# A change to a kernel

A Trainium2 kernel in Tile for eight cores. Each change is traced through the code before it is run; then its result is given, and at the end why.

## The inputs

From the reference program:

~~~python
kernel_name = 'mk_decoder_postln_d1_seqx_r8_6158b8'
~~~

The reference program's inputs, by name, type and shape, before any split over the cores:

~~~text
x: bfloat16 [32, 64, 128]
ctx_1024: bfloat16 [32, 64, 128]
L0_attn_in_proj_w: bfloat16 [384, 128]
L0_attn_in_proj_b: bfloat16 [384]
L0_attn_out_proj_w: bfloat16 [128, 128]
L0_attn_out_proj_b: bfloat16 [128]
L0_xattn_Wq: bfloat16 [128, 128]
L0_xattn_bq: bfloat16 [128]
L0_xattn_Wk: bfloat16 [128, 128]
L0_xattn_bk: bfloat16 [128]
L0_xattn_Wv: bfloat16 [128, 128]
L0_xattn_bv: bfloat16 [128]
L0_xattn_Wo: bfloat16 [128, 128]
L0_xattn_bo: bfloat16 [128]
L0_ffn_sW1: bfloat16 [1, 128, 512]
L0_ffn_sb1: bfloat16 [1, 512]
L0_ffn_sW2: bfloat16 [1, 512, 128]
L0_ffn_sb2: bfloat16 [1, 128]
L0_ffn_rW1: bfloat16 [15, 128, 256]
L0_ffn_rb1: bfloat16 [15, 256]
L0_ffn_rW2: bfloat16 [15, 256, 128]
L0_ffn_rb2: bfloat16 [15, 128]
L0_ffn_gW: bfloat16 [128, 15]
L0_ffn_gb: bfloat16 [15]
~~~

## The kernel

This version passes the check below.

~~~python
from concourse import mybir
import numpy as np
import ml_dtypes
AF = mybir.ActivationFunctionType
ALU = mybir.AluOpType
AX = mybir.AxisListType
BF = mybir.dt.bfloat16
F32 = mybir.dt.float32
EPS = 1e-5
def input_shard_spec():
    ax = ("core_a", "core_b", "hbm")
    return {"x": (None, ax, None), "ctx_1024": (ax, None, None)}
def _consts():
    p = np.arange(128)
    ident = np.eye(128)
    maskq = ((p[:, None] % 32) // 8 == np.arange(4)[None, :]).astype(np.float64)
    sel = np.zeros((128, 8, 32))
    for g in range(4):
        for b in range(8):
            sel[32 * g + b, b, :] = -1.0
    res = np.eye(128)
    res[0:127, 127] = -1.0
    res[127, :] = 0.0
    parts = [ident, maskq, -ident, sel.reshape(128, 256), res, 2.0 * res]
    return np.concatenate(parts, axis=1).astype(ml_dtypes.bfloat16)
def kernel(tc, ins, outs):
    with tc.manual_schedule():
        _body(tc, ins, outs)
def _body(tc, ins, outs):
    nc = tc.nc
    out = outs[0]
    V, A, G, SP = nc.vector, nc.scalar, nc.gpsimd, nc.sync
    def mm(o, l, r, start=True, stop=True, tp=None):
        return nc.tensor.matmul(o, lhsT=l, rhs=r, start=start, stop=stop, skip_group_check=True, tile_position=tp)
    T = nc.tensor.transpose
    cd = nc.inline_tensor(_consts(), name="kconsts")
    with tc.sbuf_pool(name="sb", bufs=1) as pool, tc.psum_pool(name="ps", bufs=1) as pp:
        def sb(name, shape, dt=BF):
            return pool.tile(shape, dt, name=name)
        def ps(name, shape, bank, dt=F32):
            return pp.tile(shape, dt, name=name, offset=2048 * bank)
        xs = sb("xs", [128, 2, 128])
        xv = ins["x"].rearrange("s (t b) e -> t b s e", t=2)
        ct = sb("ct", [128, 516])
        ws = sb("ws", [128, 3, 128])
        inb = sb("inb", [1, 384])
        cs = sb("cs", [128, 2, 128])
        wos = sb("wos", [128, 128])
        wx = sb("wx", [128, 2, 128])
        NW = 512 + 3840
        W = sb("W", [128, NW + 144])
        Wb = sb("Wb", [128, NW + 144])
        bxt = sb("bxt", [16, 4, 32])
        bv = sb("bv", [1, 128])
        wop = sb("wop", [128, 2, 8, 128])
        vxb = sb("vxb", [128, 2, 16, 2, 32])
        res = sb("res", [128, 2, 128])
        ob = sb("ob", [1, 128])
        rb2 = sb("rb2", [15, 128])
        w2s = sb("w2s", [128, 4, 128])
        w2r = sb("w2r", [128, 15, 2, 128])
        SP.dma_start(out=ws[:], in_=ins["L0_attn_in_proj_w"].rearrange("(k p) i -> p k i", p=128))
        A.dma_start(out=ct[:, 0:132], in_=cd[:, 0:132])
        A.dma_start(out=xs[:, 0, :], in_=xv[0])
        SP.dma_start(out=xs[:, 1, :], in_=xv[1])
        A.preload_act_table_set("natural_log_exp_and_others")
        SP.dma_start(out=inb[:], in_=ins["L0_attn_in_proj_b"][:].unsqueeze(0))
        SP.dma_start(out=ct[:, 132:516], in_=cd[:, 132:516])
        SP.dma_start(out=wos[:], in_=ins["L0_attn_out_proj_w"][:, :])
        SP.dma_start(out=cs[:], in_=ins["ctx_1024"].rearrange("n t e -> (n t) e").rearrange("(t p) e -> p t e", p=128))
        for i, k in enumerate(("k", "v")):
            SP.dma_start(out=wx[:, i, :], in_=ins["L0_xattn_W" + k][:, :])
        SP.dma_start(out=W[0:127, NW + 16:NW + 144], in_=ins["L0_xattn_Wq"][0:127, :])
        SP.dma_start(out=Wb[0:127, NW + 16:NW + 144], in_=ins["L0_xattn_Wq"][127:128, :].to_broadcast([127, 128]))
        SP.dma_start(out=W[0:127, 0:512], in_=ins["L0_ffn_sW1"][0, 0:127, :])
        SP.dma_start(out=Wb[0:127, 0:512], in_=ins["L0_ffn_sW1"][0, 127:128, :].to_broadcast([127, 512]))
        for e0, e1 in ((0, 7), (7, 15)):
            c = slice(512 + 256 * e0, 512 + 256 * e1)
            n = e1 - e0
            SP.dma_start(out=W[0:127, c].rearrange("d (e f) -> d e f", e=n),
                         in_=ins["L0_ffn_rW1"][e0:e1, 0:127, :].rearrange("e d f -> d e f"))
            SP.dma_start(out=Wb[0:127, c].rearrange("d (e f) -> d e f", e=n),
                         in_=ins["L0_ffn_rW1"][e0:e1, 127:128, :].rearrange("e d f -> d e f").to_broadcast([127, n, 256]))
        SP.dma_start(out=w2s[:], in_=ins["L0_ffn_sW2"][0].rearrange("(p k) d -> p k d", k=4))
        SP.dma_start(out=w2r[:], in_=ins["L0_ffn_rW2"].rearrange("e (p j) d -> p e j d", j=2))
        ones = sb("ones", [1, 256])
        V.memset(ones[:], 1.0)
        epst = sb("epst", [128, 1], F32)
        V.memset(epst[:], EPS)
        mhalf = sb("mhalf", [128, 1], F32)
        V.memset(mhalf[:], -0.5)
        nm = sb("nm", [128, 4, 32])
        V.memset(nm[:], 0.0)
        vX = sb("vX", [128, 2, 4, 4, 4, 9])
        V.memset(vX[:].rearrange("p a q h b c -> p (a q h b c)"), 0.0)
        for b4 in range(4):
            V.memset(vX[32 * b4:32 * b4 + 32, :, :, :, b4, 8:9].rearrange("p a q h c -> p (a q h) c"), 1.0)
        x1n = sb("x1n", [128, 2, 128])
        V.memset(x1n[:, :, 127:128], 1.0)
        x2n = [sb(f"x2n{p}", [128, 128]) for p in range(2)]
        for p in range(2):
            V.memset(x2n[p][:, 127:128], 1.0)
        V.memset(bxt[:], 0.0)
        wqp = sb("wqp", [128, 16, 32])
        G.memset(wqp[:], 0.0)
        V.memset(wop[:], 0.0)
        V.memset(vxb[:], 0.0)
        G.dma_start(out=ob[:], in_=ins["L0_attn_out_proj_b"][:].unsqueeze(0))
        G.dma_start(out=W[127:128, NW + 16:NW + 144], in_=ins["L0_xattn_bq"][:].unsqueeze(0))
        G.dma_start(out=Wb[127:128, NW + 16:NW + 144], in_=cd[127:128, 516:644])
        G.dma_start(out=bv[:], in_=ins["L0_xattn_bv"][:].unsqueeze(0))
        G.dma_start(out=bxt[:, :, 0:8], in_=ins["L0_xattn_bk"].rearrange("(c d) -> c d", d=8).unsqueeze(1).to_broadcast([16, 4, 8]))
        G.dma_start(out=res[0:127], in_=cd[0:127, 516:772].rearrange("p (a c) -> p a c", a=2))
        G.dma_start(out=res[127:128, 0, :], in_=ins["L0_xattn_bo"][:].unsqueeze(0))
        G.dma_start(out=res[127:128, 1, :], in_=ins["L0_ffn_sb2"][:, :])
        wo2 = ins["L0_xattn_Wo"].rearrange("(g c d) e -> g d c e", g=2, c=8)
        for g in range(2):
            for n2 in range(2):
                r = 64 * g + 32 * n2
                G.dma_start(out=wop[r:r + 8, n2, :, :], in_=wo2[g])
        G.dma_start(out=W[0:127, NW:NW + 15], in_=ins["L0_ffn_gW"][0:127, :])
        G.dma_start(out=Wb[0:127, NW:NW + 15], in_=ins["L0_ffn_gW"][127:128, :].to_broadcast([127, 15]))
        G.dma_start(out=W[127:128, NW:NW + 15], in_=ins["L0_ffn_gb"][:].unsqueeze(0))
        G.dma_start(out=W[127:128, 0:512], in_=ins["L0_ffn_sb1"][:, :])
        G.dma_start(out=W[127:128, 512:NW], in_=ins["L0_ffn_rb1"].rearrange("e f -> (e f)").unsqueeze(0))
        G.dma_start(out=rb2[:], in_=ins["L0_ffn_rb2"][:, :])
        def fold(a, b):
            V.tensor_tensor(W[0:127, a:b], W[0:127, a:b], Wb[0:127, a:b], ALU.subtract)
        ident = ct[:, 0:128]
        maskq = ct[:, 128:132]
        negi = ct[:, 132:260]
        sel = ct[:, 260:516]
        maskf = sb("maskf", [128, 4], F32)
        V.tensor_copy(maskf[:], maskq)
        xT = sb("xT", [128, 256])
        for t in range(2):
            pxT = ps(f"pxT{t}", [128, 128], 4 if t == 0 else 2, BF)
            T(pxT[:], xs[:, t, :], ident)
            V.tensor_copy(xT[:, 128 * t:128 * t + 128], pxT[:])
        pwT = ps("pwT", [128, 2, 128], 5, BF)
        pwV = ps("pwV", [128, 128], 3, BF)
        for k in range(2):
            T(pwT[:, k, :], ws[:, k, :], ident)
        T(pwV[:], ws[:, 2, :], ident)
        wT = sb("wT", [128, 3, 128])
        A.copy(wT[:, 0:2], pwT[:])
        V.tensor_copy(wT[:, 2], pwV[:])
        pQ = [ps(f"pQ{k}", [128, 256], 6 - k) for k in range(2)]
        pK = ps("pK", [128, 256], 7)
        pV = ps("pV", [128, 2, 128], 4)
        for t_, c in ((pQ[0], 0), (pQ[1], 0), (pK, 1)):
            mm(t_[:], inb[:, 128 * c:128 * c + 128], ones[:, 0:256], stop=False)
        for t_, c in ((pQ[0], 0), (pQ[1], 0), (pK, 1)):
            mm(t_[:], wT[:, c, :], xT[:], start=False)
        for bh in range(2):
            mm(pV[:, bh, :], ones[:, 0:128], inb[:, 256:384], start=(bh == 0), stop=False)
        for bh in range(2):
            mm(pV[:, bh, :], xT[:, 128 * bh:128 * bh + 128], wT[:, 2, :], start=False)
        kT = sb("kT", [128, 8, 32])
        qbd = sb("qbd", [128, 8, 4, 32])
        pQv = [t_[:].rearrange("p (b s) -> p b s", b=8) for t_ in pQ]
        qv = V.tensor_tensor(qbd[:, :, 0:2].rearrange("p b h s -> p h b s"),
                             pQv[0].unsqueeze(1).to_broadcast([128, 2, 8, 32]),
                             maskq[:, 0:2].unsqueeze(2).unsqueeze(3).to_broadcast([128, 2, 8, 32]), ALU.mult)
        for h in (2, 3):
            qa = A.activation(qbd[:, :, h], pQv[1], AF.Copy, scale=maskf[:, h:h + 1])
            tc.declare_no_dep(qa.ins, qv.ins, reason="disjoint heads")
        V.tensor_copy(kT[:].rearrange("p b s -> p (b s)"), pK[:])
        for b4 in range(4):
            r = slice(32 * b4, 32 * b4 + 32)
            A.copy(vX[r, :, :, :, b4, 0:8].rearrange("p a q h d -> p (a q h) d"), pV[r].rearrange("p a (g d) -> p (a g) d", d=8))
        pcT = ps("pcT", [128, 256], 3, BF)
        for t in range(2):
            T(pcT[:, 128 * t:128 * t + 128], cs[:, t, :], ident)
        cT = sb("cT", [128, 256])
        V.tensor_copy(cT[:], pcT[:])
        wop_perm = sb("wosp", [128, 4, 4, 8])
        V.tensor_copy(wop_perm[:], wos[:].rearrange("o (hq h d) -> o h hq d", hq=4, h=4))
        S1a = ps("S1a", [128, 4, 512], 0)
        for hq in range(4):
            r = slice(32 * hq, 32 * hq + 32)
            for b in range(8):
                mm(S1a[:, hq, 32 * b:32 * b + 32], qbd[r, b].rearrange("p h s -> p (h s)"), kT[r, b, :], tp=(32 * hq, 0))
        poW = ps("poW", [128, 128], 5, BF)
        T(poW[:], wop_perm[:].rearrange("o h q d -> o (h q d)"), ident)
        owT = sb("owT", [128, 128])
        A.copy(owT[:], poW[:])
        pVr = ps("pVr", [128, 2, 128], 6)
        for p in range(2):
            mm(pVr[:, p, :], cT[:, 128 * p:128 * p + 128], wx[:, 1, :], start=(p == 0), stop=False)
            mm(pVr[:, p, :], ones[:, 0:128], bv[:], start=False)
        vr = sb("vr", [128, 2, 128])
        A.copy(vr[:], pVr[:])
        vd = nc.dram_tensor("vscratch", [256, 128], BF)
        SP.dma_start(out=vd[:, :].rearrange("(p t) e -> t p e", p=2), in_=vr[:])
        vd4 = vd[:, :].rearrange("(p n h r) (c d) -> p n r c h d", p=2, n=2, h=16, c=16)
        for n2 in range(2):
            for p in range(2):
                for r4 in range(4):
                    SP.dma_start(out=vxb[64 * n2 + r4:64 * n2 + 64:4, p, :, n2, 0:8], in_=vd4[p, n2, r4])
        for a in range(2):
            V.tensor_reduce(nm[:, 2 * a:2 * a + 2, 0:8],
                            S1a[:, 2 * a:2 * a + 2, 0:256].rearrange("p q (b k) -> p q b k", k=32), AX.X, ALU.max)
        pnT = ps("pnT", [128, 128], 7, BF)
        T(pnT[:], nm[:].rearrange("p q b -> p (q b)"), ident)
        nmT = sb("nmT", [128, 128])
        V.tensor_copy(nmT[:], pnT[:])
        S1b = S1a[:, :, 256:512]
        for hq in range(4):
            r = slice(32 * hq, 32 * hq + 32)
            for bh in range(2):
                for b4 in range(4):
                    b = 4 * bh + b4
                    mm(S1b[32 * b4:32 * b4 + 32, hq, 128 * bh:128 * bh + 128], kT[r, b, :],
                       qbd[r, b].rearrange("p h s -> p (h s)"), start=(bh == 0), stop=False, tp=(32 * hq, 32 * b4))
        pT = sb("pT", [128, 4, 256])
        for hq in range(4):
            r = slice(32 * hq, 32 * hq + 32)
            for bh in range(2):
                mm(S1b[:, hq, 128 * bh:128 * bh + 128], sel[r, 128 * bh:128 * bh + 128], nmT[r, :],
                   start=False, tp=(32 * hq, 0))
        for a in range(2):
            A.activation(pT[:, 2 * a:2 * a + 2, :], S1a[:, 2 * a:2 * a + 2, 256:512], AF.Exp, scale=8.0 ** -0.5)
        V.tensor_tensor(wqp[:, :, 0:8], W[:, NW + 16:NW + 144].rearrange("e (c d) -> e c d", d=8),
                        Wb[:, NW + 16:NW + 144].rearrange("e (c d) -> e c d", d=8), ALU.subtract)
        fold(0, 2304)
        A1 = ps("A1", [128, 2, 4, 4, 9], 6)
        for hq in range(4):
            for bh in range(2):
                for h in range(4):
                    mm(A1[32 * h:32 * h + 32, bh, hq], pT[:, hq, 128 * bh + 32 * h:128 * bh + 32 * h + 32],
                       vX[:, bh, hq, h], tp=(0, 32 * h))
        pY = [ps(f"pY{t}", [128, 128], 4 + t) for t in range(2)]
        for t in range(2):
            mm(pY[t][:], xT[:, 128 * t:128 * t + 128], ident, stop=False)
            mm(pY[t][:], ones[:, 0:128], ob[:], start=False, stop=False)
        rc = sb("rc", [128, 2, 4, 4], F32)
        V.reciprocal(rc[:], A1[:, :, :, :, 8])
        om = sb("om", [128, 2, 4, 4, 8])
        oT = sb("oT", [128, 2, 128])
        for t in range(2):
            V.tensor_tensor(om[:, t].rearrange("p b q d -> p q b d"), A1[:, t, :, :, 0:8],
                            rc[:, t].unsqueeze(3).to_broadcast([128, 4, 4, 8]), ALU.mult)
            V.transpose(oT[:, t, :], om[:, t].rearrange("p b q d -> p (b q d)"))
            mm(pY[t][:], oT[:, t, :], owT[:], start=False)
        def heads8(pt, wsrc, src, m=8):
            for c in range(16):
                for j in range(4):
                    mm(pt[32 * j:32 * j + m, c, :], wsrc[:, m * c:m * c + m], src(j),
                       start=(m == 32 and c % 8 == 0), tp=(0, 32 * j))
        cTv = cT[:].rearrange("e (n hh j r) -> e n hh j r", n=4, hh=4, j=4)
        csrc = lambda j: cTv[:, :, :, j, :].rearrange("e n hh r -> e (n hh) r")
        pKx = ps("pKx", [128, 16, 64], 2)
        for k in range(2):
            mm(pKx[:, 8 * k:8 * k + 8, :], bxt[:].rearrange("c j d -> c (j d)"),
               ct[0:16, 8 * k:8 * k + 8].unsqueeze(2).to_broadcast([16, 8, 64]), stop=False)
        st = sb("l1s", [128, 2, 6], F32)
        mv = sb("l1m", [128, 2, 2], F32)
        rs = sb("l1r", [128, 2], F32)
        for t in range(2):
            V.bn_stats(st[:, t, :], pY[t][:])
            V.bn_aggr(mv[:, t, :], st[:, t, :])
            A.activation(rs[:, t:t + 1], mv[:, t, 1:2], AF.Ln, bias=epst[:])
            A.activation(rs[:, t:t + 1], rs[:, t:t + 1], AF.Exp, scale=-0.5)
        x1s = sb("x1s", [128, 256])
        x1sv = x1s[:].rearrange("e (s b) -> e b s", b=8)
        px1 = [ps(f"px1{t}", [128, 128], 7 * t, BF) for t in range(2)]
        for t in range(2):
            V.tensor_scalar(x1n[:, t, 0:127], pY[t][:, 0:127], mv[:, t, 0:1], rs[:, t:t + 1], ALU.subtract, ALU.mult)
            T(px1[t][:], x1n[:, t, :], ident)
            cp = A.copy if t == 0 else V.tensor_copy
            cp(x1sv[:, 4 * t:4 * t + 4, :], px1[t][:].rearrange("e (b s) -> e b s", b=4))
        x1r = sb("x1r", [128, 8, 32])
        with tc.collective(replica_groups=[list(range(8))], shared_outs=[x1r[:]], sems=1) as cc:
            cc.remote_dma_broadcast_einops(x1r[:], x1s[:], remote_sem=cc.sems[0], rearrange="R p (S c) -> S p R c")
            cc.wait_inc(cc.sems[0], 16, acquire=[x1r[:]])
        heads8(pKx, wx[:, 0], csrc)
        def pm(t):
            return t.rearrange("p c (g r) -> p c g r", r=4)
        kx = sb("kx", [128, 16, 16, 4])
        qx = sb("qx", [128, 16, 16, 4])
        A.copy(kx[:].rearrange("p g c r -> p c g r"), pm(pKx[:]))
        fold(2304, NW + 15)
        x1tok = sb("x1tok", [128, 4, 8, 8])
        G.tensor_copy(x1tok[:], x1r[:].rearrange("e R (n b) -> e n R b", n=4))
        x1v = x1r[:].rearrange("e (hh jl) (n jh r) -> e hh jl n jh r", jl=2, n=4, jh=2)
        pQx = ps("pQx", [128, 16, 64], 4)
        heads8(pQx, wqp[:].rearrange("e c d -> e (c d)"),
               lambda j: x1v[:, :, j // 2, :, j % 2, :].rearrange("e hh n r -> e n hh r"), m=32)
        qd = qx[:].rearrange("p g c r -> p c g r")
        A.copy(qd[:, :, 0:8], pm(pQx[:])[:, :, 0:8])
        V.tensor_copy(qd[:, :, 8:16], pm(pQx[:])[:, :, 8:16])
        kxv = kx[:].rearrange("p (n hh) c r -> p n hh (c r)", n=4)
        qxv = qx[:].rearrange("p (n hh) c r -> p n hh (c r)", n=4)
        S2 = [ps(f"S2{p}", [128, 4, 512], 4 * p) for p in range(2)]
        S2v = [S2[p][:, :, 0:256].rearrange("p j (h t) -> p j h t", h=4) for p in range(2)]
        E = [sb(f"E{p}", [128, 4, 4, 64]) for p in range(2)]
        En = [sb(f"En{p}", [128, 4, 4, 64]) for p in range(2)]
        mx = sb("mx", [128, 2, 64])
        lnd = sb("lnd", [128, 2, 64], F32)
        rcx = sb("rcx", [128, 2, 64])
        for p in range(2):
            for n2 in range(2):
                n = 2 * p + n2
                for hh in range(4):
                    for j in range(4):
                        r = slice(32 * j, 32 * j + 8)
                        mm(S2v[p][64 * n2:64 * n2 + 64, j, hh, :], kxv[r, n, hh], qxv[r, n, hh],
                           start=(hh == 0), stop=False, tp=(32 * j, 64 * n2))
        for p in range(2):
            V.tensor_reduce(mx[:, p, :], S2v[p].rearrange("p j h t -> p t j h"), AX.XY, ALU.max)
            for j in range(4):
                mm(S2v[p][:, j], negi, mx[:, p, :].unsqueeze(1).to_broadcast([128, 4, 64]), start=False)
            A.activation(E[p][:].rearrange("p j h t -> p j (h t)"), S2[p][:, :, 0:256], AF.Exp, scale=128.0 ** -0.5)
        for p in range(2):
            pD = ps(f"pD{p}", [128, 64], 4 * p)
            for i in range(16):
                mm(pD[:], ident, E[p][:, i // 4, i % 4, :], start=(i == 0), stop=(i == 15))
            A.activation(lnd[:, p, :], pD[:], AF.Ln)
            A.activation(rcx[:, p, :], lnd[:, p, :], AF.Exp, scale=-1.0)
            V.tensor_tensor(En[p][:], E[p][:], rcx[:, p, :].unsqueeze(1).unsqueeze(1).to_broadcast([128, 4, 4, 64]), ALU.mult)
        A.preload_act_table_set("gelu_and_others")
        obx = sb("obx", [128, 2, 8, 16, 4])
        A2 = [[ps(f"A2{p}{k}", [128, 8, 32], 4 * p + 1 + k) for k in range(2)] for p in range(2)]
        py = [ps(f"py{p}", [128, 128], 4 * p + 3) for p in range(2)]
        for p in range(2):
            for h in range(16):
                for g in range(2):
                    mm(A2[p][h // 8][64 * g:64 * g + 64, h % 8, :], vxb[:, p, h].rearrange("q n d -> q (n d)"),
                       En[p][:, h % 4, h // 4, 32 * g:32 * g + 32], tp=(0, 64 * g))
            mm(py[p][:], x1tok[:, 2 * p:2 * p + 2].rearrange("e n R b -> e (n R b)"), res[:, 0, :], stop=False)
            for k, eng in ((0, A.copy), (1, V.tensor_copy)):
                eng(obx[:, p, :, 8 * k:8 * k + 8].rearrange("q c h r -> q h c r"),
                    A2[p][k][:].rearrange("q h (c r) -> q h c r", c=8))
        mvs = {}
        def ln_stats(name, y, act=False):
            s_ = sb(name + "s", [128, 6], F32)
            m_ = sb(name + "m", [128, 2], F32)
            r_ = sb(name + "r", [128, 1], F32)
            V.bn_stats(s_[:], y)
            V.bn_aggr(m_[:], s_[:])
            if act:
                A.activation(r_[:], m_[:, 1:2], AF.Ln, bias=epst[:])
                A.activation(r_[:], r_[:], AF.Exp, scale=-0.5)
                mvs[name] = (m_, r_)
                return
            G.tensor_scalar(r_[:], m_[:, 1:2], EPS, None, ALU.add)
            G.tensor_tensor(r_[:], r_[:], mhalf[:], ALU.pow)
            mvs[name] = (m_, r_)
        def ln_apply(name, dst, y):
            m_, r_ = mvs[name]
            V.tensor_scalar(dst, y, m_[:, 0:1], r_[:], ALU.subtract, ALU.mult)
        for p in range(2):
            for c in range(8):
                for n2 in range(2):
                    mm(py[p][64 * n2:64 * n2 + 64, :], obx[:, p, c].rearrange("q h r -> q (h r)"), wop[:, n2, c, :],
                       start=False, tp=(0, 64 * n2))
            ln_stats(f"l2{p}", py[p][:])
        x2T = [sb(f"x2T{p}", [128, 128]) for p in range(2)]
        def x2_finish(p):
            ln_apply(f"l2{p}", x2n[p][:, 0:127], py[p][:, 0:127])
            px2 = ps(f"px2{p}", [128, 128], 4 * p, BF)
            T(px2[:], x2n[p][:], ident)
            V.tensor_copy(x2T[p][:], px2[:])
        gate = [sb(f"gate{p}", [128, 16], F32) for p in range(2)]
        gT = [sb(f"gT{p}", [15, 128]) for p in range(2)]
        def router(p):
            pl = ps(f"pl{p}", [128, 16], 6 if p == 0 else 4)
            mm(pl[:, 0:15], x2T[p][:], W[:, NW:NW + 15])
            m8 = sb(f"m8{p}", [128, 8], F32)
            V.max(m8[:], pl[:, 0:15])
            nm8 = sb(f"nm8{p}", [128, 1], F32)
            V.tensor_scalar(nm8[:], m8[:, 0:1], -0.5, None, ALU.mult)
            msk = sb(f"msk{p}", [128, 15], F32)
            V.tensor_scalar(msk[:], pl[:, 0:15], m8[:, 2:3], None, ALU.is_ge)
            th = sb(f"th{p}", [128, 15], F32)
            A.activation(th[:], pl[:, 0:15], AF.Tanh, bias=nm8[:], scale=0.5)
            den = sb(f"den{p}", [128, 15], F32)
            V.tensor_scalar(den[:], th[:], -1.0, 1.0, ALU.mult, ALU.add)
            V.reciprocal(den[:], den[:])
            ex = sb(f"ex{p}", [128, 15], F32)
            V.scalar_tensor_tensor(ex[:], th[:], 1.0, den[:], ALU.add, ALU.mult)
            sm = sb(f"sm{p}", [128, 1], F32)
            V.tensor_reduce(sm[:], ex[:], AX.X, ALU.add)
            V.reciprocal(sm[:], sm[:])
            V.scalar_tensor_tensor(gate[p][:, 0:15], ex[:], sm[:], msk[:], ALU.mult, ALU.mult)
            gbf = sb(f"gbf{p}", [128, 15])
            V.tensor_copy(gbf[:], gate[p][:, 0:15])
            return gbf
        def gate_T(p, gbf):
            pg = ps(f"pg{p}", [128, 128], 4, BF)
            T(pg[0:15, :], gbf[:], ident)
            V.tensor_copy(gT[p][:], pg[0:15, :])
        w1sv = W[:, 0:512].rearrange("d (p k) -> d k p", k=4)
        w1rv = W[:, 512:NW].rearrange("d (e p j) -> d e j p", e=15, j=2)
        groups = [[("s", k) for k in range(4)] + [("r", e, j) for e in (0, 1) for j in (0, 1)]]
        for e0 in (2, 6, 10, 14):
            groups.append([("r", e, j) for e in range(e0, min(e0 + 4, 15)) for j in (0, 1)])
        NG = len(groups)
        steps = [(p, g) for p in range(2) for g in range(NG)]
        hbs, ygs = {}, {}
        F = [None, None]
        def up(i):
            p, g = steps[i]
            grp = groups[g]
            H = ps(f"H{i}", [128, 8, 128], 2 * (i % 2))
            for k, ch in enumerate(grp):
                w = w1sv[:, ch[1], :] if ch[0] == "s" else w1rv[:, ch[1], ch[2], :]
                mm(H[:, k, :], w, x2T[p][:], start=(k % 4 == 0))
            hb = sb(f"hb{i}", [128, 8, 128])
            A.activation(hb[:, 0:len(grp), :], H[:, 0:len(grp), :], AF.Gelu)
            if i == len(steps) - 1:
                A.preload_act_table_set("natural_log_exp_and_others")
            hbs[i] = hb
        def down(i):
            p, g = steps[i]
            grp, hb = groups[g], hbs[i]
            exps = [(ch[1], k) for k, ch in enumerate(grp) if ch[0] == "r" and ch[2] == 0]
            ne = len(exps)
            Y = ps(f"Y{i}", [128, 4, 128], 6 + i % 2)
            for q, (e, k) in enumerate(exps):
                mm(Y[:, q, :], hb[:, k, :], w2r[:, e, 0, :], start=(q == 0), stop=False)
                mm(Y[:, q, :], hb[:, k + 1, :], w2r[:, e, 1, :], start=False)
            if g == 0:
                F[p] = ps(f"F{p}", [128, 128], 5 - p)
                mm(F[p][:], x2T[p][:], res[:, 1, :], start=True, stop=False)
                for k in range(4):
                    mm(F[p][:], hb[:, k, :], w2s[:, k, :], start=False, stop=False)
            yg = sb(f"yg{i}", [128, 4, 128])
            e0 = exps[0][0]
            V.tensor_tensor(yg[:, 0:ne, :], Y[:, 0:ne, :],
                            gate[p][:, e0:e0 + ne].unsqueeze(2).to_broadcast([128, ne, 128]), ALU.mult)
            ygs[i] = (yg, ne)
        def acc(i):
            p, g = steps[i]
            yg, ne = ygs[i]
            for q in range(ne):
                mm(F[p][:], ident, yg[:, q, :], start=False)
            if g == 1:
                mm(F[p][:], gT[p][:], rb2[:], start=False)
        every = [sb(f"every{p}", [64, 8, 256]) for p in range(2)]
        ov = out.rearrange("(R p n) (u two) e -> p (n u) R (two e)", R=8, p=2, two=2)
        def finish(p):
            ln_stats(f"l3{p}", F[p][:], act=(p == 1))
            yo = sb(f"yo{p}", [128, 128])
            ln_apply(f"l3{p}", yo[:], F[p][:])
            with tc.collective(replica_groups=[list(range(8))], shared_outs=[every[p][:]], sems=1) as cc:
                cc.remote_dma_broadcast_einops(every[p][:], yo[:], remote_sem=cc.sems[0], repeat="R (p two) f -> S p R (two f)",
                                               sizes={"two": 2})
                cc.wait_inc(cc.sems[0], 16, acquire=[every[p][:]])
                SP.dma_start(out=ov[p], in_=every[p][:])
        gb_ = [None, None]
        x2_finish(0)
        gb_[0] = router(0)
        up(0)
        up(1)
        x2_finish(1)
        for i in range(2, len(steps) + 2):
            if i == 2:
                gate_T(0, gb_[0])
            if i == 4:
                gb_[1] = router(1)
            if i == 5:
                gate_T(1, gb_[1])
            if i < len(steps):
                up(i)
            if 0 <= i - 1 < len(steps) and i >= 2:
                if i == 2:
                    down(0)
                down(i - 1)
            if 0 <= i - 2 < len(steps):
                acc(i - 2)
                if steps[i - 2][1] == NG - 1:
                    finish(steps[i - 2][0])
~~~

## The check

Each version is built for the chip and then run in the instruction-level simulator with its race detector on. The run must end, and the outputs must be finite and agree with the reference within bounds. A version can fail by a data race, a semaphore race, a deadlock, NaN or inf, wrong values, a read of memory that it has not written, or a refusal by the build. The simulator fills memory that was never written with NaN and refuses most reads of bytes that still belong to an earlier tile. Tile gives a tile its slot at its first write; tiles of one tag take their slots in the order in which the code first writes them, while other ready work may be reordered; a deadlock over slots is found when the kernel is built.

## Change 1, to the kernel above

~~~diff
--- before.py
+++ after.py
@@ -39,10 +39,11 @@
             return pool.tile(shape, dt, name=name)
         def ps(name, shape, bank, dt=F32):
             return pp.tile(shape, dt, name=name, offset=2048 * bank)
-        xs = sb("xs", [128, 2, 128])
+        xs = [sb(f"xs{t}", [128, 128]) for t in range(2)]
         xv = ins["x"].rearrange("s (t b) e -> t b s e", t=2)
         ct = sb("ct", [128, 516])
-        ws = sb("ws", [128, 3, 128])
+        ws = sb("ws", [128, 2, 128])
+        wv = sb("wv", [128, 128])
         inb = sb("inb", [1, 384])
         cs = sb("cs", [128, 2, 128])
         wos = sb("wos", [128, 128])
@@ -59,30 +60,31 @@
         rb2 = sb("rb2", [15, 128])
         w2s = sb("w2s", [128, 4, 128])
         w2r = sb("w2r", [128, 15, 2, 128])
-        SP.dma_start(out=ws[:], in_=ins["L0_attn_in_proj_w"].rearrange("(k p) i -> p k i", p=128))
+        wsv = ins["L0_attn_in_proj_w"].rearrange("(k p) i -> p k i", p=128)
+        SP.dma_start(out=ws[:, 0:2], in_=wsv[:, 0:2])
         A.dma_start(out=ct[:, 0:132], in_=cd[:, 0:132])
-        A.dma_start(out=xs[:, 0, :], in_=xv[0])
-        SP.dma_start(out=xs[:, 1, :], in_=xv[1])
+        SP.dma_start(out=xs[0][:], in_=xv[0])
+        A.dma_start(out=xs[1][:], in_=xv[1])
         A.preload_act_table_set("natural_log_exp_and_others")
         SP.dma_start(out=inb[:], in_=ins["L0_attn_in_proj_b"][:].unsqueeze(0))
+        SP.dma_start(out=wv[:], in_=wsv[:, 2])
+        SP.dma_start(out=cs[:], in_=ins["ctx_1024"].rearrange("n t e -> (n t) e").rearrange("(t p) e -> p t e", p=128))
+        SP.dma_start(out=wos[:], in_=ins["L0_attn_out_proj_w"][:, :])
         SP.dma_start(out=ct[:, 132:516], in_=cd[:, 132:516])
-        SP.dma_start(out=wos[:], in_=ins["L0_attn_out_proj_w"][:, :])
-        SP.dma_start(out=cs[:], in_=ins["ctx_1024"].rearrange("n t e -> (n t) e").rearrange("(t p) e -> p t e", p=128))
-        for i, k in enumerate(("k", "v")):
+        for i, k in ((1, "v"), (0, "k")):
             SP.dma_start(out=wx[:, i, :], in_=ins["L0_xattn_W" + k][:, :])
         SP.dma_start(out=W[0:127, NW + 16:NW + 144], in_=ins["L0_xattn_Wq"][0:127, :])
         SP.dma_start(out=Wb[0:127, NW + 16:NW + 144], in_=ins["L0_xattn_Wq"][127:128, :].to_broadcast([127, 128]))
         SP.dma_start(out=W[0:127, 0:512], in_=ins["L0_ffn_sW1"][0, 0:127, :])
         SP.dma_start(out=Wb[0:127, 0:512], in_=ins["L0_ffn_sW1"][0, 127:128, :].to_broadcast([127, 512]))
-        for e0, e1 in ((0, 7), (7, 15)):
+        def load_w1(e0, e1):
             c = slice(512 + 256 * e0, 512 + 256 * e1)
             n = e1 - e0
             SP.dma_start(out=W[0:127, c].rearrange("d (e f) -> d e f", e=n),
                          in_=ins["L0_ffn_rW1"][e0:e1, 0:127, :].rearrange("e d f -> d e f"))
             SP.dma_start(out=Wb[0:127, c].rearrange("d (e f) -> d e f", e=n),
                          in_=ins["L0_ffn_rW1"][e0:e1, 127:128, :].rearrange("e d f -> d e f").to_broadcast([127, n, 256]))
-        SP.dma_start(out=w2s[:], in_=ins["L0_ffn_sW2"][0].rearrange("(p k) d -> p k d", k=4))
-        SP.dma_start(out=w2r[:], in_=ins["L0_ffn_rW2"].rearrange("e (p j) d -> p e j d", j=2))
+        load_w1(0, 7)
         ones = sb("ones", [1, 256])
         V.memset(ones[:], 1.0)
         epst = sb("epst", [128, 1], F32)
@@ -92,9 +94,7 @@
         nm = sb("nm", [128, 4, 32])
         V.memset(nm[:], 0.0)
         vX = sb("vX", [128, 2, 4, 4, 4, 9])
-        V.memset(vX[:].rearrange("p a q h b c -> p (a q h b c)"), 0.0)
-        for b4 in range(4):
-            V.memset(vX[32 * b4:32 * b4 + 32, :, :, :, b4, 8:9].rearrange("p a q h c -> p (a q h) c"), 1.0)
+        G.memset(vX[:].rearrange("p a q h b c -> p (a q h b c)"), 0.0)
         x1n = sb("x1n", [128, 2, 128])
         V.memset(x1n[:, :, 127:128], 1.0)
         x2n = [sb(f"x2n{p}", [128, 128]) for p in range(2)]
@@ -103,7 +103,9 @@
         V.memset(bxt[:], 0.0)
         wqp = sb("wqp", [128, 16, 32])
         G.memset(wqp[:], 0.0)
-        V.memset(wop[:], 0.0)
+        for b4 in range(4):
+            G.memset(vX[32 * b4:32 * b4 + 32, :, :, :, b4, 8:9].rearrange("p a q h c -> p (a q h) c"), 1.0)
+        G.memset(wop[:], 0.0)
         V.memset(vxb[:], 0.0)
         G.dma_start(out=ob[:], in_=ins["L0_attn_out_proj_b"][:].unsqueeze(0))
         G.dma_start(out=W[127:128, NW + 16:NW + 144], in_=ins["L0_xattn_bq"][:].unsqueeze(0))
@@ -130,28 +132,28 @@
         maskq = ct[:, 128:132]
         negi = ct[:, 132:260]
         sel = ct[:, 260:516]
+        xT = sb("xT", [128, 256])
+        for t in range(2):
+            pxT = ps(f"pxT{t}", [128, 128], 4 if t == 0 else 2, BF)
+            T(pxT[:], xs[t][:], ident)
+            V.tensor_copy(xT[:, 128 * t:128 * t + 128], pxT[:])
+            if t == 0:
+                pwT = ps("pwT", [128, 2, 128], 5, BF)
+                for k in range(2):
+                    T(pwT[:, k, :], ws[:, k, :], ident)
         maskf = sb("maskf", [128, 4], F32)
         V.tensor_copy(maskf[:], maskq)
-        xT = sb("xT", [128, 256])
-        for t in range(2):
-            pxT = ps(f"pxT{t}", [128, 128], 4 if t == 0 else 2, BF)
-            T(pxT[:], xs[:, t, :], ident)
-            V.tensor_copy(xT[:, 128 * t:128 * t + 128], pxT[:])
-        pwT = ps("pwT", [128, 2, 128], 5, BF)
         pwV = ps("pwV", [128, 128], 3, BF)
-        for k in range(2):
-            T(pwT[:, k, :], ws[:, k, :], ident)
-        T(pwV[:], ws[:, 2, :], ident)
         wT = sb("wT", [128, 3, 128])
         A.copy(wT[:, 0:2], pwT[:])
-        V.tensor_copy(wT[:, 2], pwV[:])
         pQ = [ps(f"pQ{k}", [128, 256], 6 - k) for k in range(2)]
         pK = ps("pK", [128, 256], 7)
         pV = ps("pV", [128, 2, 128], 4)
+        for k in range(2):
+            mm(pQ[k][:], inb[:, 0:128], ones[:], stop=False)
         for t_, c in ((pQ[0], 0), (pQ[1], 0), (pK, 1)):
-            mm(t_[:], inb[:, 128 * c:128 * c + 128], ones[:, 0:256], stop=False)
-        for t_, c in ((pQ[0], 0), (pQ[1], 0), (pK, 1)):
-            mm(t_[:], wT[:, c, :], xT[:], start=False)
+            mm(t_[:], wT[:, c, :], xT[:], start=(c == 1))
+        T(pwV[:], wv[:], ident)
         for bh in range(2):
             mm(pV[:, bh, :], ones[:, 0:128], inb[:, 256:384], start=(bh == 0), stop=False)
         for bh in range(2):
@@ -166,6 +168,7 @@
             qa = A.activation(qbd[:, :, h], pQv[1], AF.Copy, scale=maskf[:, h:h + 1])
             tc.declare_no_dep(qa.ins, qv.ins, reason="disjoint heads")
         V.tensor_copy(kT[:].rearrange("p b s -> p (b s)"), pK[:])
+        V.tensor_copy(wT[:, 2], pwV[:])
         for b4 in range(4):
             r = slice(32 * b4, 32 * b4 + 32)
             A.copy(vX[r, :, :, :, b4, 0:8].rearrange("p a q h d -> p (a q h) d"), pV[r].rearrange("p a (g d) -> p (a g) d", d=8))
@@ -194,10 +197,13 @@
         vd = nc.dram_tensor("vscratch", [256, 128], BF)
         SP.dma_start(out=vd[:, :].rearrange("(p t) e -> t p e", p=2), in_=vr[:])
         vd4 = vd[:, :].rearrange("(p n h r) (c d) -> p n r c h d", p=2, n=2, h=16, c=16)
+        load_w1(7, 15)
         for n2 in range(2):
             for p in range(2):
                 for r4 in range(4):
-                    SP.dma_start(out=vxb[64 * n2 + r4:64 * n2 + 64:4, p, :, n2, 0:8], in_=vd4[p, n2, r4])
+                    (SP if p else A).dma_start(out=vxb[64 * n2 + r4:64 * n2 + 64:4, p, :, n2, 0:8], in_=vd4[p, n2, r4])
+        SP.dma_start(out=w2s[:], in_=ins["L0_ffn_sW2"][0].rearrange("(p k) d -> p k d", k=4))
+        SP.dma_start(out=w2r[:], in_=ins["L0_ffn_rW2"].rearrange("e (p j) d -> p e j d", j=2))
         for a in range(2):
             V.tensor_reduce(nm[:, 2 * a:2 * a + 2, 0:8],
                             S1a[:, 2 * a:2 * a + 2, 0:256].rearrange("p q (b k) -> p q b k", k=32), AX.X, ALU.max)
@@ -241,6 +247,7 @@
         for t in range(2):
             V.tensor_tensor(om[:, t].rearrange("p b q d -> p q b d"), A1[:, t, :, :, 0:8],
                             rc[:, t].unsqueeze(3).to_broadcast([128, 4, 4, 8]), ALU.mult)
+        for t in range(2):
             V.transpose(oT[:, t, :], om[:, t].rearrange("p b q d -> p (b q d)"))
             mm(pY[t][:], oT[:, t, :], owT[:], start=False)
         def heads8(pt, wsrc, src, m=8):
@@ -289,7 +296,7 @@
                lambda j: x1v[:, :, j // 2, :, j % 2, :].rearrange("e hh n r -> e n hh r"), m=32)
         qd = qx[:].rearrange("p g c r -> p c g r")
         A.copy(qd[:, :, 0:8], pm(pQx[:])[:, :, 0:8])
-        V.tensor_copy(qd[:, :, 8:16], pm(pQx[:])[:, :, 8:16])
+        A.copy(qd[:, :, 8:16], pm(pQx[:])[:, :, 8:16])
         kxv = kx[:].rearrange("p (n hh) c r -> p n hh (c r)", n=4)
         qxv = qx[:].rearrange("p (n hh) c r -> p n hh (c r)", n=4)
         S2 = [ps(f"S2{p}", [128, 4, 512], 4 * p) for p in range(2)]
@@ -319,7 +326,6 @@
             A.activation(lnd[:, p, :], pD[:], AF.Ln)
             A.activation(rcx[:, p, :], lnd[:, p, :], AF.Exp, scale=-1.0)
             V.tensor_tensor(En[p][:], E[p][:], rcx[:, p, :].unsqueeze(1).unsqueeze(1).to_broadcast([128, 4, 4, 64]), ALU.mult)
-        A.preload_act_table_set("gelu_and_others")
         obx = sb("obx", [128, 2, 8, 16, 4])
         A2 = [[ps(f"A2{p}{k}", [128, 8, 32], 4 * p + 1 + k) for k in range(2)] for p in range(2)]
         py = [ps(f"py{p}", [128, 128], 4 * p + 3) for p in range(2)]
@@ -355,10 +361,10 @@
                 for n2 in range(2):
                     mm(py[p][64 * n2:64 * n2 + 64, :], obx[:, p, c].rearrange("q h r -> q (h r)"), wop[:, n2, c, :],
                        start=False, tp=(0, 64 * n2))
-            ln_stats(f"l2{p}", py[p][:])
+            ln_stats(f"l2{p}", py[p][:], act=True)
+        A.preload_act_table_set("gelu_and_others")
         x2T = [sb(f"x2T{p}", [128, 128]) for p in range(2)]
         def x2_finish(p):
-            ln_apply(f"l2{p}", x2n[p][:, 0:127], py[p][:, 0:127])
             px2 = ps(f"px2{p}", [128, 128], 4 * p, BF)
             T(px2[:], x2n[p][:], ident)
             V.tensor_copy(x2T[p][:], px2[:])
@@ -375,6 +381,8 @@
             V.tensor_scalar(msk[:], pl[:, 0:15], m8[:, 2:3], None, ALU.is_ge)
             th = sb(f"th{p}", [128, 15], F32)
             A.activation(th[:], pl[:, 0:15], AF.Tanh, bias=nm8[:], scale=0.5)
+            return th, msk
+        def router2(p, th, msk):
             den = sb(f"den{p}", [128, 15], F32)
             V.tensor_scalar(den[:], th[:], -1.0, 1.0, ALU.mult, ALU.add)
             V.reciprocal(den[:], den[:])
@@ -394,8 +402,8 @@
         w1sv = W[:, 0:512].rearrange("d (p k) -> d k p", k=4)
         w1rv = W[:, 512:NW].rearrange("d (e p j) -> d e j p", e=15, j=2)
         groups = [[("s", k) for k in range(4)] + [("r", e, j) for e in (0, 1) for j in (0, 1)]]
-        for e0 in (2, 6, 10, 14):
-            groups.append([("r", e, j) for e in range(e0, min(e0 + 4, 15)) for j in (0, 1)])
+        for e0, e1 in ((2, 6), (6, 10), (10, 13), (13, 15)):
+            groups.append([("r", e, j) for e in range(e0, e1) for j in (0, 1)])
         NG = len(groups)
         steps = [(p, g) for p in range(2) for g in range(NG)]
         hbs, ygs = {}, {}
@@ -430,6 +438,10 @@
             e0 = exps[0][0]
             V.tensor_tensor(yg[:, 0:ne, :], Y[:, 0:ne, :],
                             gate[p][:, e0:e0 + ne].unsqueeze(2).to_broadcast([128, ne, 128]), ALU.mult)
+            if ne >= 2:
+                h = ne // 2
+                V.tensor_tensor(yg[:, 0:h, :], yg[:, 0:h, :], yg[:, ne - h:ne, :], ALU.add)
+                ne = ne - h
             ygs[i] = (yg, ne)
         def acc(i):
             p, g = steps[i]
@@ -449,26 +461,29 @@
                                                sizes={"two": 2})
                 cc.wait_inc(cc.sems[0], 16, acquire=[every[p][:]])
                 SP.dma_start(out=ov[p], in_=every[p][:])
-        gb_ = [None, None]
-        x2_finish(0)
-        gb_[0] = router(0)
+        NS = len(steps)
+        for p in range(2):
+            ln_apply(f"l2{p}", x2n[p][:, 0:127], py[p][:, 0:127])
+            if p == 0:
+                x2_finish(0)
+        r0 = router(0)
         up(0)
+        x2_finish(1)
+        g0 = router2(0, *r0)
         up(1)
-        x2_finish(1)
-        for i in range(2, len(steps) + 2):
-            if i == 2:
-                gate_T(0, gb_[0])
+        up(2)
+        gate_T(0, g0)
+        for i in range(2, NS + 3):
             if i == 4:
-                gb_[1] = router(1)
+                r1 = router(1)
+                g1 = router2(1, *r1)
             if i == 5:
-                gate_T(1, gb_[1])
-            if i < len(steps):
+                gate_T(1, g1)
+            if 2 < i < NS:
                 up(i)
-            if 0 <= i - 1 < len(steps) and i >= 2:
-                if i == 2:
-                    down(0)
-                down(i - 1)
-            if 0 <= i - 2 < len(steps):
-                acc(i - 2)
-                if steps[i - 2][1] == NG - 1:
-                    finish(steps[i - 2][0])
+            if i - 2 < NS:
+                down(i - 2)
+            if 0 <= i - 3:
+                acc(i - 3)
+                if steps[i - 3][1] == NG - 1:
+                    finish(steps[i - 3][0])
~~~

### Trace

1. The hunks, in order.
 - `xs` becomes two tiles `xs0`, `xs1`. `ws` shrinks to two blocks, and a new tile `wv` takes the third.
 - Loads are reordered across the SP and A queues, `load_w1` becomes a function, and `w2s`/`w2r` load later.
 - The memsets of `vX` and `wop` move from V to G.
 - The transposes of `xs` and `ws` interleave (banks 4, 2, 5). `pwV` (bank 3) is transposed later, and the copy `V.tensor_copy(wT[:, 2], pwV[:])` leaves its place.
 - The bias matmul of `pK` goes, with `start=(c == 1)` on its only matmul.
 - `V.tensor_copy(wT[:, 2], pwV[:])` reappears after the copy into `kT`.
 - The `vxb` loads split between A and SP. `V.transpose` gets its own loop. Half of `qd` moves to A.
 - The gelu preload moves after the l2 statistics, which now use A. `ln_apply` moves out of `x2_finish`.
 - `router` splits, the groups are regrouped, `yg` is pair-summed, and the tail loop is shifted by one.

2. Input tiles. `T(pxT[:], xs[t][:], ident)` reads `xs0`/`xs1`, each written by `dma_start(out=xs[t][:], in_=xv[t])`. `ws[:, k, :]` for k = 0, 1 is filled by `in_=wsv[:, 0:2]`, and `wv` by `wsv[:, 2]`, a [128, 128] view. All the names have writers before their reads.

3. G memsets. `vX`, `wqp` and `wop` are SBUF tiles, which GpSimd may write. The ones into `vX[..., b4, 8:9]` follow the zero memset in trace order and touch the same partitions on the same core. The later `A.copy(vX[r, ..., 0:8])` writes other columns, and `G.dma_start(out=wop[...])` comes after the zero fill. Tile tracks these overlaps, so nothing is open here.

4. Does dropping the bias of `pK` change values? The score is q·(k + bk). The term q·bk is the same for every key of a query, so it cancels in the softmax over keys. `kT` feeds both S1a (row maximum) and S1b (scores), so maximum and scores shift alike. For `pK` the only matmul now has start true, while `pQ[0]` and `pQ[1]` get their start from the bias matmul and `start=False` after it. The accumulation flags are consistent.

5. Where is `wT[:, 2]` written, and where is it read first? After the change the lines run in this order:
 - `wT = sb("wT", [128, 3, 128])`
 - `A.copy(wT[:, 0:2], pwT[:])`, which writes blocks 0 and 1 only
 - matmuls for `pQ[0]`, `pQ[1]`, `pK`, reading `wT[:, 0]` and `wT[:, 1]`
 - `T(pwV[:], wv[:], ident)`
 - `mm(pV[:, bh, :], ones[:, 0:128], inb[:, 256:384], ...)`
 - `mm(pV[:, bh, :], xT[:, 128 * bh:128 * bh + 128], wT[:, 2, :], start=False)` for bh = 0, 1
 - the `qbd` writes, then `V.tensor_copy(kT..., pK[:])`
 - `V.tensor_copy(wT[:, 2], pwV[:])`

6. Is the `pV` matmul moved by some hunk? The first hunk covers old lines 130-157 and new 132-159, ending in the unchanged context `for bh in range(2):`. The next starts at old 166, new 168. The offset is +2 on both sides, so nothing between them changed, and the body that reads `wT[:, 2, :]` stays above the moved copy.

7. Could Tile or the schedule put the copy first? The dependency is drawn from access history in trace order. At the `pV` matmul no earlier instruction has written bytes 512-767 of each partition of `wT` (block 2: 128 bf16, 256 bytes). The later copy is a write after a read, so it waits for the matmul. The order is fixed the wrong way round on every schedule.

8. Could those bytes hold something useful? `wT` is a named tile in a `bufs=1` pool with its own place, and its only writers are the two copies. On both trips, bh = 0 and bh = 1, the moving operand is 128 columns nobody has written. The simulator has NaN there. The product would enter `pV`, pass through `A.copy(vX...)` into A1, and reach every token's attention output. The first wrong event is the read itself.

9. The remaining places. `pcT` in bank 3 follows the copy out of `pwV`, so the bank is free by then. `A.copy(qd[:, :, 8:16], ...)` reads PSUM on ScalarE, which is allowed. `om[:, t]` is written in the first loop, before `V.transpose` in the second.

10. The tail. `ln_apply` for p = 0 precedes `x2_finish(0)`, and for p = 1 it precedes `x2_finish(1)`. `th` uses Tanh after the gelu preload, as earlier. `up(2)` takes banks 0-1, whose H0 the Gelu of `up(0)` has read. The first trip i = 2 runs `down(0)`; i = 3 runs `up(3)`, `down(1)`, `acc(0)`; i = 7 runs `up(7)`, `down(5)`, `acc(4)`, `finish(0)`; i = 12 runs only `acc(9)` and `finish(1)`. F1 (bank 4) first appears at i = 7, after `gate_T(1)` at i = 5.

11. Pair sums. For ne = 4, h = 2 adds slots 2, 3 into 0, 1 and leaves 2. For ne = 3, h = 1 adds slot 2 into 0 and leaves slots 0 and 1. For ne = 2 one slot remains. Every expert is counted once.

12. Weighing. One fault stands: the `pV` matmul reads `wT[:, 2, :]` before its only writer, certainly and on all eight cores. The NaN that would follow in `pV` is its consequence, so the read of unwritten memory ranks ahead of a NaN verdict, though that verdict is the nearest alternative. The forecast is a failure by reading memory that was never written.

Verdict before the run: it reads memory that it has not written, or goes out of bounds (chance of passing: 3 in 100).

### Result

The version read memory that it had not written, or went out of bounds.

~~~text
concourse.bass_interp.WorkerFailure: Worker process crashed during simulation: 1 (exit code 1), 2 (exit code 1), 3 (exit code 1), 4 (exit code 1), 5 (exit code 1), 6 (exit code 1), 7 (exit code 1), 8 (exit code 1)
Worker 1 raised RuntimeError: Attempt to read data for sbuf tensor wT_196 (id: 37) accessed memory that's uninitialized
(The other workers' errors are in this exception's `raised`, and on stderr.)
~~~

## Trying a fix

Step 5 found it: the uninitialized `wT_196` of worker 1's error is `wT`, read as `wT[:, 2, :]` by the `pV` matmuls. A repair must put those reads behind the copy from `pwV`; moving them down keeps the change's order of `qbd`, `kT` and `wT[:, 2]` on VectorE.

~~~diff
--- before.py
+++ after.py
@@ -157,6 +157,4 @@
         for bh in range(2):
             mm(pV[:, bh, :], ones[:, 0:128], inb[:, 256:384], start=(bh == 0), stop=False)
-        for bh in range(2):
-            mm(pV[:, bh, :], xT[:, 128 * bh:128 * bh + 128], wT[:, 2, :], start=False)
         kT = sb("kT", [128, 8, 32])
         qbd = sb("qbd", [128, 8, 4, 32])
@@ -170,4 +168,6 @@
         V.tensor_copy(kT[:].rearrange("p b s -> p (b s)"), pK[:])
         V.tensor_copy(wT[:, 2], pwV[:])
+        for bh in range(2):
+            mm(pV[:, bh, :], xT[:, 128 * bh:128 * bh + 128], wT[:, 2, :], start=False)
         for b4 in range(4):
             r = slice(32 * b4, 32 * b4 + 32)
~~~

Both matmuls now follow the only writer of block 2 and precede the copies of `pV` into `vX`. Their bias matmuls stay earlier, and no other start touches bank 4 in between, so accumulation holds. `pcT` still takes bank 3 after the copy. What remains is a fault hidden so far: the GpSimd memsets of `vX` start at different partitions, so their ordering could matter, or the rounding of the pair sums. Both look less likely than a pass. Chance of passing: 88 in 100.

The patched version passed the check.

The run confirms that the moved reads pass the check, and it does not cover a chip, since the patched version was not run on one. The patch cures the fault and leaves the VectorE order of the change as it was. No TensorE instruction stands between the old and the new place of the two `pV` matmuls, so TensorE's order is unchanged: the matmuls, with the transposes into `pcT` behind them as before, now wait for the copy out of `pwV`, which stands after `qbd` and `kT` on VectorE. Moving the copy up, right behind `T(pwV[:], wv[:], ident)`, would serve too.

## Why change 1 failed

The deciding rule is that SBUF may not be read before it is written; it comes from the check. Tile draws its dependencies from the order of the code, so it cannot bring forward a writer that stands below its reader. Before the change, `V.tensor_copy(wT[:, 2], pwV[:])` stood above the `pV` matmuls and protected them. On a chip, by the code, the value projection would multiply whatever bytes lay in the block, so `pV`, `vX` and the attention output would be wrong.

The trace in hindsight. Step 5 decided it by listing the writers and readers of `wT[:, 2]` in order; steps 6 and 7 closed the two escapes, a moved matmul and a reordered copy. The byte range 512-767 and the pair sums in step 11 recount as written. Step 3 has a false clause: the ones into `vX[..., b4, 8:9]` are not all written by the core that zeroed those partitions. The GpSimd cores of an instruction are counted from its operand's start partition, so for b4 = 1, 2 and 3 cores 0 and 1 write the ones on partitions that cores 2 to 7 zeroed. The Trainium skill's page "GPSIMD Engine Reference" says that consecutive Pool instructions are no barrier between these cores, so program order alone does not make that pair safe on a chip. This had no part in the failure, and the patched version keeps the same memsets and passes the check. The first run settles that the read is reported before any NaN in an output. The patched version, which differs from the failing one only in the place of two `pV` matmuls, settles the doubts about the dropped `pK` bias, the later gelu preload and the shifted tail, within the check.

To carry over. When a change delays a copy that fills one slice of a tile shared by several matmuls, list every reader of that slice and check that each still stands below the copy in the code.
